# A change to a kernel

A Trainium2 kernel in raw Bass. Each change is traced through the code before it is run; then its result is given, and at the end why.

## The inputs

From the reference program:

~~~python
kernel_name = 'mk_gnn_preln_d4_gnn_r16_704b61'
~~~

The reference program's inputs, by name, type and shape:

~~~text
x: float32 [512, 512]
src: int32 [16384]
dst: int32 [16384]
edge_type_2: int32 [16384]
edge_weight: float32 [16384]
node_vec1: float32 [512, 1]
L0_gnn_W_gcn: float32 [2, 512, 512]
L0_gnn_b_gcn: float32 [2, 512]
L0_gnn_W_mlp: float32 [2, 512, 512]
L0_gnn_b_mlp: float32 [2, 512]
L1_gnn_f_w1: float32 [64, 16]
L1_gnn_f_b1: float32 [16]
L1_gnn_f_w2: float32 [16, 16]
L1_gnn_f_b2: float32 [16]
L1_gnn_s1_w: float32 [4, 16, 512]
L1_gnn_s1_b: float32 [4, 512]
L1_gnn_b1_w: float32 [4, 16, 512]
L1_gnn_b1_b: float32 [4, 512]
L1_gnn_wq: float32 [4, 512, 512]
L1_gnn_bq: float32 [4, 512]
L1_gnn_wk: float32 [4, 512, 512]
L1_gnn_bk: float32 [4, 512]
L1_gnn_wv: float32 [4, 512, 512]
L1_gnn_bv: float32 [4, 512]
L1_gnn_wo: float32 [4, 512, 512]
L1_gnn_bo: float32 [4, 512]
L1_gnn_s2_w: float32 [4, 16, 512]
L1_gnn_s2_b: float32 [4, 512]
L1_gnn_b2_w: float32 [4, 16, 512]
L1_gnn_b2_b: float32 [4, 512]
L1_gnn_m_w1: float32 [4, 512, 512]
L1_gnn_m_b1: float32 [4, 512]
L1_gnn_m_w2: float32 [4, 512, 512]
L1_gnn_m_b2: float32 [4, 512]
L2_gnn_W: float32 [512, 512]
L2_gnn_b: float32 [512]
L2_gnn_diffusion_weights: float32 [4]
L3_gnn_basis1: float32 [30, 512, 512]
L3_gnn_att1: float32 [2, 30]
L3_gnn_gate_w1: float32 [2, 512, 1]
L3_gnn_root1: float32 [512, 512]
L3_gnn_bias1: float32 [512]
L3_gnn_basis2: float32 [30, 512, 512]
L3_gnn_att2: float32 [2, 30]
L3_gnn_gate_w2: float32 [2, 512, 1]
L3_gnn_root2: float32 [512, 512]
L3_gnn_bias2: float32 [512]
~~~

## The kernel

This version passes the check below. Parts that the changes do not touch are left out, as marked.

~~~python
from contextlib import ExitStack
import concourse.bass as bass
from concourse import mybir
ALU = mybir.AluOpType
ACT = mybir.ActivationFunctionType
AX = mybir.AxisListType
F32 = mybir.dt.float32
F32R = mybir.dt.float32r
I32 = mybir.dt.int32
I16 = mybir.dt.int16
U8 = mybir.dt.uint8
P = 128
NODES = 512
D = 512
NT = NODES // P
# ... lines 16 to 33 left out
HEADS = 4
DH = D // HEADS
BLOCKS = 4
FREQS = 32
PERIOD = 16
COND = 16
BASES = 30
QUADS = 4
STRIPS = 4
STRIP = P // STRIPS
GROUPS = 4
ROWS_IN_GROUP = STRIPS
RUN = GROUPS * ROWS_IN_GROUP
SET_ROWS = QUADS * RUN
LAYER_SETS = D // SET_ROWS
SETS = 2 * LAYER_SETS
BLOCK_SETS = 2
EARLY_SETS = 6
PASS_GROUPS = NODES // P * GROUPS
QSLOTS = 3
# ... lines 54 to 59 stand in the diff
MAGIC = 1.5 * 2 ** 23
TURN = 6.283185
class Tiles:
    def __init__(self, names, base, banks=None):
        self.at = {n: j for j, n in enumerate(names)}
        self.base, self.n, self.banks = base, len(names), banks
        self.end = base + len(names)
    def bank(self, name):
        return self.banks[name] if self.banks else self.at[name] % RING
def l1_order():
    ln = lambda s, t: [("S" + s, t), ("B" + s, t)]
    scores = lambda h: [("s", h, j) for j in range(NT)]
    PT = lambda h: [("PT", h, m) for m in range(NT)]
    o = ln("a", 0) + ln("a", 1) + [("Ta", 0)] + ln("a", 2) + [("Ta", 1), ("v", 0)] + ln("a", 3)
    o += [("Ta", 2), ("v", 1), ("Ta", 3)]
    o += [("q", 0), ("k", 0), ("v", 2)] + scores(0) + [("q", 1), ("k", 1)]
    for h in range(1, HEADS):
        o += PT(h - 1) + ([("v", 3)] if h == 1 else []) + scores(h) + [("PV", h - 1)]
        if h + 1 < HEADS:
            o += [("q", h + 1), ("k", h + 1)]
    o += PT(HEADS - 1) + [("PV", HEADS - 1)]
    o += [("o", 0), ("o", 1)] + ln("b", 0) + ln("b", 1) + [("o", 2), ("Tb", 0), ("Tb", 1)] + ln("b", 2)
    o += [("o", 3)] + ln("b", 3) + [("Tb", 2), ("Tb", 3)]
    o += [("M", m) for m in range(KT)] + [("X", t) for t in range(NT)]
    return o
def program(nc, x_d, src_d, dst_d, type_d, w_d, noise_d, l0, l1, l2, l3, out_d, mix_d, ct_d, x_s):
    top = ExitStack()
    with top:
        def sb(name, shape, dt=F32, ctx=top):
            return ctx.enter_context(nc.sbuf_tensor(name, shape, dt))
# ... lines 90 to 103 stand in the diff
        n3 = Tiles([("T", t) for t in range(4)]
                   + [n for l in range(2) for n in [("g", l)] + [("Z", l, r, t) for r in range(2) for t in range(4)]
                      + [("R", l, t) for t in range(4)]], n2.end)
        def highs(names, base):
            return {n: base + j for j, n in enumerate(names)}, base + len(names)
        hi0, e = highs([n for n in n0.at if n[0] in ("T", "V", "Y", "G", "U") or n[:2] == ("H", 0)], 0)
        HI1 = e
        names1 = [n for n in order1 if n[0] in ("Ta", "v", "q", "k", "PT", "PV", "Tb", "M")]
        hi1 = {n: j for j, n in enumerate(names1)}
        PERH = len(names1)
        hi2, e = highs([n for n in n2.at if n[0] == "T" or n[1] < STEPS], HI1 + BLOCKS * PERH)
        hi3, e = highs([n for n in n3.at if n[0] in ("T", "Z") or (n[0] == "R" and n[1] == 0)], e)
        x = sb("x", [P, NT, D])
        mask = sb("mask", [P, NT, NODES])
        xn0 = mask
        adj = sb("adj", [P, NT, NODES], U8)
        ident = sb("ident", [P, P])
        ones = sb("ones", [P, P])
        sel = sb("sel", [P, 7, P], F32R)
        stk = sb("stk", [P, NODES], F32R)
# ... lines 124 to 132 left out
        mv = sb("mv", [P, NT, 2])
        ve = sb("ve", [P, NT])
        rstd = sb("rstd", [P, NT])
        pace = sb("pace", [P, 64])
        nmean = sb("nmean", [P, NT])
# ... lines 138 to 228 left out
        hv = sb("hv", [P, 2, D], ctx=ec)
        slope = sb("slope", [P, 2, D], ctx=ec)
        ln_c = sb("ln_c", [P, NT, NODES], ctx=ec)
# ... lines 232 to 235 left out
        xl = sb("xl", [P, NT, D], ctx=c1)
# ... lines 237 to 273 left out
        ring = top.enter_context(nc.psum_tensor("ring", [P, RING, 512], F32))
# ... lines 275 to 286 left out
        tile_taken = sem("tile_taken")
# ... lines 288 to 303 left out
        ct_stored = sem("ct_stored")
# ... lines 305 to 318 left out
        cnt_act = sem("cnt_act")
# ... lines 320 to 328 left out
        ln_rstd = sem("ln_rstd")
        ln_xn = sem("ln_xn")
# ... lines 331 to 334 left out
        xl_ready = sem("xl_ready")
# ... lines 336 to 360 left out
        def last_use(w):
            if w < W1:
                return n0.base + n0.at[(("V", 3), ("Y", 3), ("U", 3), ("H", 1, 3))[w]]
            if w < W2:
                i, j = divmod(w - W1, 6)
                return n1.base + i * PER + n1.at[(("v", "q", "k", "o", "M", "X")[j], 3)]
# ... lines 367 to 381 left out
        def set_rows(t):
            if isinstance(t, int) and t < LAYER_SETS:
                return 0, t * SET_ROWS
            return 1, (t - LAYER_SETS) * SET_ROWS
        def quad_place(t, k):
            if isinstance(t, int) and t < EARLY_SETS:
# ... lines 388 to 391 left out
        def pass_quad(k):
            held = mask if k == QSLOTS else quad[:, k, :, :]
            return held[0:QUADS * BASES, :, :]
        @block.sync
        def _(sp):
# ... lines 397 to 420 left out
            vecs = [l0["b_mlp"][0:1], l0["b_gcn"][1:2], l0["b_mlp"][1:2]]
            vecs += [b.rearrange("(a d) -> a d", a=1) for b in (l2["b"], l3["bias"][0], l3["bias"][1])]
            for j, v in zip((0, 2, 3, 4, 5, 6), vecs):
# ... lines 424 to 431 left out
            assert n_small[0] == SMALL
            def load_cond(b, n, ready):
                if ready is not None:
# ... lines 435 to 443 left out
            def load_group(t, k):
                if not isinstance(t, int) or t >= EARLY_SETS:
# ... lines 446 to 479 left out
            for r in range(2):
                sp.dma_start(ct_d[r], CT[r][:]).then_inc(ct_stored, 16)
# ... lines 482 to 486 left out
            sp.wait_ge(tile_taken, n0.end)
            sp.dma_start(rows(x_s), x[:]).then_inc(x_stored, 16)
            def block_loads(i, nxt, last):
# ... lines 490 to 502 left out
                if last:
                    sp.wait_ge(tile_taken, n1.base + i * PER + n1.at[("PT", HEADS - 1, NT - 1)] + 1)
# ... lines 505 to 514 left out
            sp.wait_ge(tile_taken, n2.base)
# ... lines 516 to 523 left out
            for t in range(NT):
                sp.wait_ge(tile_taken, n3.base + n3.at[("R", 1, t)] + 1)
# ... lines 526 to 528 left out
        def _(pool):
# ... lines 530 to 535 left out
            for clear in (ident, ones, half, zero_l):
                v = clear[:].bitcast(F32) if clear is zero_l else clear[:]
                last = g.memset(v, 1.0 if clear is ones else -0.5 if clear is half else 0.0)
# ... lines 539 to 562 left out
            for l in range(2):
                for r in range(2):
                    c = slice(0, WINDOW - STRIP // 2) if r == 0 else slice(WINDOW - STRIP // 2, WINDOW)
                    last = g.tensor_scalar(att_shift[0:QUADS * BASES, l, c], iota[0:QUADS * BASES, c], place[0:QUADS * BASES, r:r + 1],
                                           att[0:QUADS * BASES, l, r:r + 1], ALU.is_equal, ALU.mult)
# ... lines 568 to 591 left out
            def inverse_root(n, t):
                pool.wait_ge(ln_var, n + 1)
                g.tensor_tensor(rstd[:, t:t + 1], ve[:, t:t + 1], half[:, 0:1], ALU.pow).then_inc(ln_rstd, 1)
            pool.wait_ge(const_ready, 3)
            pool.wait_ge(ln_var, NT)
            g.tensor_tensor(rstd[:], ve[:], half[:], ALU.pow).then_inc(ln_rstd, NT)
            pool.wait_ge(ln_rstd, NT)
            g.tensor_tensor(nmean[:], mv[:, :, 0], rstd[:], ALU.mult).then_inc(mean_step, 1)
            pool.wait_ge(mean_step, 1)
            g.tensor_scalar(nmean[:], nmean[:], -1.0, None, ALU.mult).then_inc(ln_xn, NT)
            pool.wait_ge(marks_made, 1)
            low_weight(0, slot(0))
            low_weight(1, slot(1))
            pool.wait_ge(deg_step, 1)
            g.tensor_tensor(dg[:, 2, :], dg[:, 1, :], half[:], ALU.pow).then_inc(deg_pool, 1)
            low_weight(2, slot(2))
            for j in range(NT):
                pool.wait_ge(tile_taken, n0.base + n0.at[("C", j)] + 1)
                g.tensor_scalar(both[:, j, :], both[:, j, :], 1.0, None, ALU.min).then_inc(adj_step, 1)
                pool.wait_ge(adj_step, 2 * j + 1)
                d = both[:, j, j * P:(j + 1) * P]
# ... lines 613 to 621 stand in the diff
                for t in range(NT):
                    inverse_root(i * 8 + (12 + t), t)
                for j in (5, 6):
                    low_weight(i * 6 + (W1 + j), j % 3)
                for t in range(NT):
                    inverse_root(i * 8 + (16 + t), t)
            with pool.Fori(0, BLOCKS) as i:
                block_lows(i)
            for t in range(NT):
                inverse_root(44 + t, t)
            for w in (W3, W3 + 1):
                low_weight(w, slot(w))
            for t in range(NT):
                inverse_root(48 + t, t)
            for w in range(W3 + 2, W3 + 6):
                low_weight(w, slot(w))
        @block.scalar
        def _(act):
            a = nc.scalar
            def load_weight(s, source, freed=None):
                if freed is not None:
# ... lines 643 to 658 left out
            def bank(T, name):
                return ring[:, T.bank(name), :]
            def high(T, base, name, out, func=ACT.Copy, **kw):
                act.wait_ge(tile_ready, base + (T.at[name] + 1))
                src = bank(T, name)
# ... lines 664 to 676 left out
            act.wait_ge(tile_ready, pre.base + pre.at["tab"] + 1)
            a.activation(vals[:, :, 1].bitcast(F32R), ring[:, pre.bank("tab"), 3 * P:4 * P], ACT.Copy).then_inc(whi_ready, 1)
# ... lines 679 to 683 left out
            def distance(s, n, e, count):
                act.wait_ge(onehot_used, n + 1)
                a.activation(ohs[:, s, :], iota[:], ACT.Abs, bias=minus_srcT[:, e]).then_inc(distance_ready, count)
            def same_source(s, n, count):
                act.wait_ge(distance_ready, n + 1)
                a.activation(ohs[:, s, :], ohs[:, s, :].bitcast(F32), ACT.Relu, bias=1.0, scale=-1.0).then_inc(src_ready, count)
# ... lines 690 to 737 left out
            act.wait_ge(ln_xn, NT)
            for t in range(NT):
                a.activation(xn0[:, t, :], x[:, t, :], ACT.Relu, bias=nmean[:, t:t + 1], scale=rstd[:, t:t + 1]).then_inc(h0_hi, 1)
# ... lines 741 to 745 left out
            for t in range(NT):
                high(n0, n0.base, ("T", t), hb_h[0][:, :, t * P:(t + 1) * P])
            hw(1)
            act.wait_ge(emb_step, 4)
            a.activation(rnd[:], noise[:], ACT.Sin, scale=TURN).then_inc(emb_act, 1)
            hw(2)
            for m in range(KT):
                high(n0, n0.base, ("V", m), hb_h[1][:, m, :])
            lw(3)
            act.wait_ge(tile_taken, n0.base + n0.at["z1"] + 1)
            a.activation(sil[0][:], sil[1][:], ACT.Exp, scale=-1.0).then_inc(emb_act, 1)
            for m in range(NT):
                act.wait_ge(deg_step, 7 + m)
                a.activation(An_h[:, m, :], Araw[:, m, :], ACT.Copy).then_inc(deg_act, 1)
            take_set(NT)
            for t in range(NT):
                high(n0, n0.base, ("Y", t), hb_h[0][:, t, :])
            lw(4)
            def log_counts(j):
                act.wait_ge(cnt_step, 2 * j + 2)
                a.activation(ln_c[:, j, :], ln_c[:, j, :], ACT.Ln).then_inc(cnt_act, 1)
            def leak(l, t):
                act.wait_ge(tile_ready, n0.base + n0.at[("H", l, t)] + 1)
# ... lines 769 to 774 stand in the diff
                a.activation(hb_h[1][:, t, :], hv[:, t % 2, :], ACT.Copy).then_inc(hi_ready, 1)
            for m in range(KT):
                high(n0, n0.base, ("G", m), hb_h[0][:, m, :])
            hw(3)
            log_counts(0)
            log_counts(1)
            for m in range(KT):
                high(n0, n0.base, ("U", m), hb_h[1][:, m, :])
                if m + 2 < NT:
                    log_counts(m + 2)
            lw(5)
# ... lines 786 to 794 stand in the diff
                    high(n1, b, name, out, func)
                def hwi(j):
                    high_weight(j % 3, i * 2 + (W1 + j) // 3)
                def lwi(j, freed):
                    source = weight_source(W1 + 6 * i + j) if last else block_weight(i + j // 6, j % 6)
                    load_weight(j % 3, source, freed)
                def after(name):
                    return b + (n1.at[name] + 1)
                def exps(h):
                    pr = probs_of[h % 2]
                    for j in range(NT):
                        act.wait_ge(tile_taken, after(("s", h, j)))
                        a.activation(pr[:, j, :], pr[:, j, :], ACT.Exp, bias=nmin[:, h % 2, j:j + 1], scale=-1.0,
                                     accum_out=rsum[:, h % 2, j:j + 1]).then_inc(exp_ready, 1)
                def norm_rows(s, t):
                    hi(("T" + s, t), yT_h[:, :, t * P:(t + 1) * P])
                def value(t):
                    hi(("v", t), vm_h[:, t, :])
                def query(h):
                    hi(("q", h), qk_h[:, 0, :])
# ... lines 815 to 824 left out
                def scale_probs(h):
                    act.wait_ge(rden_ready, i * (2 * HEADS) + (2 * h + 2))
                    pr = probs_of[h % 2]
                    for j in range(NT):
                        a.activation(pr[:, j, :], pr[:, j, :], ACT.Copy, scale=rden[:, h % 2, j:j + 1]).then_inc(probs_ready, 1)
# ... lines 830 to 870 left out
                for m in range(KT):
                    hi(("M", m), vm_h[:, m, :], ACT.Relu)
# ... lines 873 to 881 left out
            for t in range(NT):
                high(n2, n2.base, ("T", t), y2T_h[:, :, t * P:(t + 1) * P])
# ... lines 884 to 887 left out
            for k in range(1, STEPS):
                hw(W3 + k - 1)
                for t in range(NT):
                    high(n2, n2.base, ("A", k, t), cur_h[:, k % 2, t, :], ACT.Identity, scale=rinv[:, t:t + 1])
# ... lines 892 to 897 left out
            for t in range(NT):
                high(n3, n3.base, ("T", t), hT_h[0][:, :, t * P:(t + 1) * P])
            for l in range(2):
                act.wait_ge(tile_ready, n3.base + n3.at[("g", l)] + 1)
                a.activation(ge[:], ring[:, n3.bank(("g", l)), 0:2 * NT], ACT.Exp, scale=-1.0).then_inc(gate_exp, 1)
                act.wait_ge(gate_step, l + 1)
                for r in range(2):
                    for t in range(NT):
                        high(n3, n3.base, ("Z", l, r, t), Z_h[:, r, t, :], ACT.Identity,
                             scale=gate[:, 2 * t + r:2 * t + r + 1])
                    if l == 0:
                        lw(W3 + 3 + r)
                if l == 0:
                    hw(W3 + 3)
                    for m in range(KT):
                        high(n3, n3.base, ("R", 0, m), hT_h[1][:, m, :], ACT.Relu)
# ... lines 914 to 918 left out
        def _(dve):
# ... lines 920 to 922 left out
            def bank(T, name):
                return ring[:, T.bank(name), :]
            def ready(T, base, name):
                dve.wait_ge(tile_ready, base + (T.at[name] + 1))
            def taken(T, base, name):
                dve.wait_ge(tile_taken, base + (T.at[name] + 1))
            def low(T, base, name, hi_count, out, hi, func=None, scalar=None):
                dve.wait_ge(hi_ready, hi_count + 1)
                src = bank(T, name)
                if len(out.shape) == 3:
                    src = src.rearrange("p (a b) -> p a b", a=out.shape[1])
                if func is None:
                    v.tensor_tensor(out, src, f(hi), ALU.subtract).then_inc(tile_taken, 1)
                else:
                    v.scalar_tensor_tensor(out, src, scalar, f(hi), func, ALU.subtract).then_inc(tile_taken, 1)
# ... lines 938 to 941 left out
            def norm_stats(src, t, n):
                v.bn_stats(stats[:, t, :], src).then_inc(ln_stats, 1)
                dve.wait_ge(ln_stats, n + 1)
                hold()
                v.bn_aggr(mv[:, t, :], stats[:, t, :]).then_inc(ln_mv, 1)
                dve.wait_ge(ln_mv, n + 1)
                v.tensor_scalar(ve[:, t:t + 1], mv[:, t, 1:2], EPS, None, ALU.add).then_inc(ln_var, 1)
            def normalise(out, src, t, n):
                dve.wait_ge(ln_rstd, n + 1)
                v.tensor_scalar(out, src, mv[:, t, 0:1], rstd[:, t:t + 1], ALU.subtract, ALU.mult).then_inc(ln_xn, 1)
# ... lines 952 to 955 left out
            v.tensor_scalar(turn_f[:], turn_no[:], 1.0, None, ALU.mult)
# ... lines 957 to 960 left out
            for r in range(2):
                last = v.tensor_scalar(place[:, r:r + 1], quadno[:], float(GROUPS), float(GROUPS - 1 + r * (STRIP // 2) - CENTRE), ALU.mult, ALU.add)
            last.then_inc(att_step, 1)
            dve.wait_ge(table_ready, 1)
            v.scalar_tensor_tensor(turn_of[:, 2, :], turn_of[:, 0, :], BODY - 1.0, turn_of[:, 1, :], ALU.is_le, ALU.mult
# ... lines 966 to 976 left out
            v.tensor_tensor(turn_hit[:], tile_hit[:].unsqueeze(2).broadcast_to([P, HALVES, TURNS]),
                            turn_of[:, 2, :].unsqueeze(1).broadcast_to([P, HALVES, TURNS]), ALU.mult).then_inc(table_ready, 1)
            v.tensor_copy(half_hit[:], tile_hit[:].unsqueeze(2).broadcast_to([P, HALVES, TURNS])).then_inc(table_ready, 1)
            dve.wait_ge(whi_ready, 1)
            ready(pre, pre.base, "tab")
            tab = bank(pre, "tab")
            v.tensor_scalar(minus_srcT[:], tab[:, 0:P], -1.0, float(CENTRE), ALU.mult, ALU.add)
# ... lines 984 to 986 left out
            v.tensor_tensor(vals[:, :, 3], tab[:, 3 * P:4 * P], vals[:, :, 1], ALU.subtract).then_inc(tile_taken, 1)
            ready(pre, pre.base, "flag")
            hits = bank(pre, "flag")
            v.scalar_tensor_tensor(unit_none[:], hits[:, 4:8:2], 0.0, last_turn[:].broadcast_to([P, 2]), ALU.is_equal, ALU.mult
                                   ).then_inc(unit_step, 1)
            dve.wait_ge(unit_step, 3)
            v.scalar_tensor_tensor(unit_hit[:, 1:3], hits[:, 0:4:2], 1.0, unit_none[:], ALU.min, ALU.max).then_inc(tile_taken, 1)
            ready(pre, pre.base, "rank")
            rank = bank(pre, "rank")
            v.tensor_scalar(unit_rank[:], rank[:, 0:2], float(CENTRE + 1), None, ALU.subtract).then_inc(unit_step, 1)
            v.scalar_tensor_tensor(unit_first[:], rank[:, 2:4], 1.0, first_code[:], ALU.is_equal, ALU.mult).then_inc(tile_taken, 1)
            dve.wait_ge(unit_step, 4)
            for c in range(2):
                v.tensor_scalar(unit_at[:, c, :], iota[:, 0:UNITS], unit_rank[:, c:c + 1], f(unit_hit[:, c + 1:c + 2]), ALU.is_equal, ALU.mult)
                if c == 0:
                    taken(pre, pre.base, "rank")
                    v.tensor_scalar(unit_code[:], unit_first[:], turn_f[:], None, ALU.add).then_inc(unit_step, 1)
            dve.wait_ge(unit_step, 5)
            v.tensor_tensor(unit_codes[:], unit_code[:].unsqueeze(2).broadcast_to([P, 2, WORD]),
                            unit_scale[:].unsqueeze(1).broadcast_to([P, 2, WORD]), ALU.mult).then_inc(unit_step, 1)
            ready(pre, pre.base, "words")
            v.tensor_copy(words[:], bank(pre, "words")[0:1, 0:WORDS + 1]).then_inc(tile_taken, 1)
            dve.wait_ge(tile_taken, pre.end)
            dve.drain().then_inc(flags_ready, 1)
            def selectors():
                v.tensor_scalar(selv[:, 1, :, :], selv[:, 0, :, :], 0.0, None, ALU.is_ge).then_inc(sel_step, 1)
                dve.wait_ge(sel_step, 1)
                v.scalar_tensor_tensor(sel[:].rearrange("p a b -> p (a b)"), selv[:, 0, :, :].rearrange("p a b -> p (a b)"), 1.0,
                                       selv[:, 1, :, :].rearrange("p a b -> p (a b)"), ALU.is_le, ALU.mult).then_inc(sel_step, 1)
                v.tensor_scalar(rowno[:], rowno[:], 1, None, ALU.bitwise_and).then_inc(sel_step, 1)
                dve.wait_ge(sel_step, 3)
                v.tensor_scalar(minus_odd[:], rowno[:], -1.0, None, ALU.mult).then_inc(sel_step, 1)
                ready(n0, n0.base, "vecs")
                gates = bank(n0, "vecs")[:, 0:4 * KT].rearrange("p (l r k) -> p l k r", l=2, r=2)
                bias = bank(n0, "vecs")[:, 4 * KT:5 * KT].unsqueeze(2).broadcast_to([P, KT, 2])
                v.tensor_copy(gwh[:], gates).then_inc(sel_step, 1)
                v.tensor_copy(bgh[:], bias).then_inc(sel_step, 1)
                dve.wait_ge(sel_step, 6)
                v.tensor_tensor(gwl[:], gates, f(gwh[:]), ALU.subtract).then_inc(sel_step, 1)
                v.tensor_tensor(bgl[:], bias, f(bgh[:]), ALU.subtract).then_inc(tile_taken, 1)
                taken(n0, n0.base, "vecs")
                dve.drain().then_inc(sel_step, 1)
            def bias_of_rows():
                ready(n0, n0.base, "c0")
                v.tensor_tensor(bias_raw[0:2, :], bias_raw[0:2, :], bank(n0, "c0")[0:2, :], ALU.add).then_inc(tile_taken, 1)
                taken(n0, n0.base, "c0")
                v.tensor_copy(bias_rows[:], bias_raw[:]).then_inc(sel_step, 1)
                dve.wait_ge(sel_step, 9)
                v.scalar_tensor_tensor(bias_rows[:], f(bias_rows[:]), minus_odd[:], bias_raw[:], ALU.mult, ALU.add).then_inc(sel_step, 1)
            def angles():
                dve.wait_ge(const_ready, 3)
                dve.wait_ge(small_loaded, 16 * SMALL)
                v.tensor_scalar(noise[:], noise[:], freq[:], 1.0 / PERIOD, ALU.mult, ALU.mult).then_inc(emb_step, 1)
                dve.wait_ge(emb_step, 1)
                v.tensor_scalar(noise[:], noise[:], quarter[:], None, ALU.add).then_inc(emb_step, 1)
                dve.wait_ge(emb_step, 2)
                v.tensor_scalar(rnd[:], noise[:], MAGIC, MAGIC, ALU.add, ALU.subtract).then_inc(emb_step, 1)
                dve.wait_ge(emb_step, 3)
                v.tensor_tensor(noise[:], noise[:], rnd[:], ALU.subtract).then_inc(emb_step, 1)
            def silu_argument():
                ready(n0, n0.base, "z1")
                v.tensor_scalar(sil[1][:], bank(n0, "z1")[0:COND, :], fb1[:], None, ALU.add).then_inc(tile_taken, 1)
            def silu():
                dve.wait_ge(emb_act, 2)
                v.tensor_scalar(sil[0][:], sil[0][:], 1.0, None, ALU.add).then_inc(emb_step, 1)
# ... lines 1052 to 1054 left out
                v.tensor_tensor(sil[0][:], sil[0][:], sil[1][:], ALU.mult).then_inc(emb_step, 1)
            def stack_conditioning():
                xn_c = selv[:, 0, 0:NT, :].rearrange("p a b -> p (a b)")
                ready(n0, n0.base, "z2")
                v.tensor_scalar(xn_c, bank(n0, "z2"), cb[:], None, ALU.add).then_inc(tile_taken, 1)
                taken(n0, n0.base, "z2")
                v.tensor_copy(stk[:], xn_c).then_inc(emb_step, 1)
                dve.wait_ge(emb_step, 8)
                v.scalar_tensor_tensor(stk[:], f(stk[:]), minus_low[:], xn_c, ALU.mult, ALU.add).then_inc(emb_step, 1)
            def split_cond(n, count):
# ... lines 1065 to 1067 left out
                v.scalar_tensor_tensor(cond[:, 2 * n:2 * n + 2, :], f(cond[:, 2 * n:2 * n + 2, :]), minus_loww[:], craw[:],
                                       ALU.mult, ALU.add).then_inc(cond_ready, 1)
# ... lines 1070 to 1073 left out
            def destination(half, s, e):
                at = iota[:, bass.ds(half * HALF, HALF)]
                out = ohd[:, s, :, :].rearrange("p a (b d) -> p (a b) d", b=2)
                return v.scalar_tensor_tensor(out, at.unsqueeze(1).broadcast_to([P, 4, HALF]), dstT[:, e],
                                              vals[:, e, :].rearrange("p a b -> p (a b)").unsqueeze(2).broadcast_to([P, 4, HALF]),
                                              ALU.is_equal, ALU.mult)
            def evict(m, r, done):
# ... lines 1081 to 1083 left out
                v.tensor_tensor(Araw[c, m, :], ring[HALF:P, 2 * r + 1:2 * r + 2, :], Araw[c, m, :], ALU.add).then_inc(half_dve, 1)
# ... lines 1085 to 1122 left out
            for t in range(NT):
                dve.wait_ge(ln_stats, t + 1)
                v.bn_aggr(mv[:, t, :], stats[:, t, :]).then_inc(ln_mv, 1)
            dve.wait_ge(ln_mv, NT)
            v.tensor_scalar(ve[:], mv[:, :, 1], EPS, None, ALU.add).then_inc(ln_var, NT)
# ... lines 1128 to 1143 left out
            for t in range(NT):
                c = slice(t * P, (t + 1) * P)
                low_of(("T", t), hb_l[0][:, :, c], hb_h[0][:, :, c])
            angles()
            selectors()
            ready(n0, n0.base, "deg")
            v.tensor_copy(dg[:, 0, :], bank(n0, "deg")[:, 0:2 * NT:2]).then_inc(tile_taken, 1)
            taken(n0, n0.base, "deg")
            v.tensor_scalar(dg[:, 1, :], dg[:, 0, :], 1e-37, None, ALU.max).then_inc(deg_step, 1)
            dve.wait_ge(deg_pool, 1)
            v.scalar_tensor_tensor(dg[:, 3, :], dg[:, 0, :], 0.0, dg[:, 2, :], ALU.is_gt, ALU.mult).then_inc(deg_step, 1)
            dve.wait_ge(deg_step, 2)
            for j in range(NT):
                v.tensor_scalar(diag[:, j, :], ident[:], dg[:, 3, j:j + 1], None, ALU.mult).then_inc(deg_step, 1)
            for m in range(KT):
                low_of(("V", m), hb_l[1][:, m, :], hb_h[1][:, m, :])
            ready(n0, n0.base, "dinv")
            v.tensor_copy(D2[:], bank(n0, "dinv")).then_inc(tile_taken, 1)
            taken(n0, n0.base, "dinv")
            for m in range(NT):
                v.scalar_tensor_tensor(Araw[:, m, :], Araw[:, m, :], dg[:, 3, m:m + 1], D2[:], ALU.mult, ALU.mult).then_inc(deg_step, 1)
            silu_argument()
            bias_of_rows()
            for m in range(NT):
                dve.wait_ge(deg_act, m + 1)
                v.tensor_tensor(An_l[:, m, :], Araw[:, m, :], f(An_h[:, m, :]), ALU.subtract).then_inc(deg_step, 1)
            for t in range(2):
                low_of(("Y", t), hb_l[0][:, t, :], hb_h[0][:, t, :])
            silu()
            for t in range(2, NT):
                low_of(("Y", t), hb_l[0][:, t, :], hb_h[0][:, t, :])
            stack_conditioning()
            def counts(j):
                ready(n0, n0.base, ("C", j))
                C = bank(n0, ("C", j))
                v.tensor_scalar(mask[:, j, :], C, 0.0, NOEDGE, ALU.is_equal, ALU.mult).then_inc(cnt_step, 1)
# ... lines 1180 to 1191 stand in the diff
                dve.wait_ge(leaky_ready, 4 * l + t + 1)
            for t in range(NT):
                leaky(0, t)
                dve.wait_ge(hi_ready, hi0[("H", 0, t)] + 1)
                v.tensor_tensor(hb_l[1][:, t, :], hv[:, t % 2, :], f(hb_h[1][:, t, :]), ALU.subtract).then_inc(tile_taken, 1)
                v.tensor_tensor(CT[0][:, t, :], Csum[:, t, :], CT[1][:, t, :], ALU.subtract).then_inc(ct_ready, 1)
            split_cond(0, 0)
            for m in range(KT):
                low_of(("G", m), hb_l[0][:, m, :], hb_h[0][:, m, :])
            dve.wait_ge(emb_step, 9)
            counts(0)
            counts(1)
            for m in range(KT):
                low_of(("U", m), hb_l[1][:, m, :], hb_h[1][:, m, :])
                if m + 2 < NT:
# ... lines 1207 to 1231 stand in the diff
                def lo(name, out, hi, **kw):
                    low(n1, b, name, hb + hi1[name], out, hi, **kw)
                def stats_of(n, name, t):
                    taken(n1, b, (name, t))
                    norm_stats(xl[:, t, :], t, n)
                def conditioned(s, t):
                    n = i * 8 + (8 + 4 * "ab".index(s) + t)
                    dve.wait_ge(ln_mv, n + 1)
                    ready(n1, b, ("S" + s, t))
                    v.scalar_tensor_tensor(yp[:, t, :], xl[:, t, :], mv[:, t, 0:1], bank(n1, ("S" + s, t)), ALU.subtract,
                                           ALU.mult).then_inc(tile_taken, 1)
                    dve.wait_ge(ln_rstd, n + 1)
                    taken(n1, b, ("S" + s, t))
                    ready(n1, b, ("B" + s, t))
                    v.scalar_tensor_tensor(yp[:, t, :], yp[:, t, :], rstd[:, t:t + 1], bank(n1, ("B" + s, t)), ALU.mult,
                                           ALU.add).then_inc(tile_taken, 1)
                def transposed(s, t):
                    c = slice(t * P, (t + 1) * P)
                    lo(("T" + s, t), yT_l[:, :, c], yT_h[:, :, c])
                def value(t):
                    lo(("v", t), vm_l[:, t, :], vm_h[:, t, :])
                def residual(name, t):
                    ready(n1, b, (name, t))
                    v.tensor_tensor(xl[:, t, :], xl[:, t, :], bank(n1, (name, t)), ALU.add).then_inc(tile_taken, 1)
                def masked(h):
                    if h == 1:
                        dve.wait_ge(x_stored, 16)
                    for j in range(NT):
                        ready(n1, b, ("s", h, j))
                        hold()
                        v.tensor_tensor_reduce(out=probs_of[h % 2][:, j, :], in0=bank(n1, ("s", h, j)), in1=mask[:, j, :],
                                               scale=-SCALE, scalar=3e38, op0=ALU.add, op1=ALU.min,
                                               accum_out=nmin[:, h % 2, j:j + 1]).then_inc(tile_taken, 1)
                def inverse_sums(h):
# ... lines 1266 to 1269 left out
                    v.tensor_tensor(rden[:, h % 2, :], rden[:, h % 2, :], hasedge[:], ALU.mult).then_inc(rden_ready, 1)
# ... lines 1271 to 1285 left out
                v.scalar_tensor_tensor(brow[:], f(brow[:]), minus_odd[:], braw[:], ALU.mult, ALU.add).then_inc(brow_ready, 1)
# ... lines 1287 to 1334 left out
            dve.wait_ge(tile_taken, n2.base)
            dve.wait_ge(x_loaded, 32)
            for t in range(NT):
                v.tensor_tensor(x[:, t, :], x[:, t, :], xl[:, t, :], ALU.add).then_inc(l2_step, 1)
            dve.wait_ge(ln_rstd, 44)
            for t in range(NT):
                dve.wait_ge(l2_step, STEPS + t + 1)
                norm_stats(x[:, t, :], t, 44 + t)
            for t in range(NT):
                normalise(y2[:, t, :], x[:, t, :], t, 44 + t)
                dve.wait_ge(ln_xn, 2 * NT + t + 1)
                v.tensor_scalar(y2[:, t, :], y2[:, t, :], 0.0, None, ALU.max).then_inc(y_ready, 1)
            v.tensor_copy(adj_r[:], adj[:]).then_inc(l2_step, 1)
            for t in range(NT):
                c = slice(t * P, (t + 1) * P)
                low(n2, n2.base, ("T", t), hi2[("T", t)], y2T_l[:, :, c], y2T_h[:, :, c])
            base = STEPS + NT + 1
            for t in range(NT):
                dve.wait_ge(hi_ready, hi2[("A", 0, t)] + 1)
                v.tensor_scalar(acc2[:, t, :], bank(n2, ("A", 0, t)), dw[:, 0:1], None, ALU.mult).then_inc(l2_step, 1)
                low(n2, n2.base, ("A", 0, t), hi2[("A", 0, t)], cur_l[:, 0, t, :], cur_h[:, 0, t, :])
            for k in range(1, STEPS + 1):
                for t in range(NT):
# ... lines 1358 to 1363 left out
                    ins = v.scalar_tensor_tensor(acc2[:, t, :], bank(n2, name), rdw[:, k - 1, t:t + 1], acc2[:, t, :], ALU.mult, ALU.add)
                    if k < STEPS:
                        ins.then_inc(l2_step, 1)
                        low(n2, n2.base, name, hi2[name], cur_l[:, k % 2, t, :], cur_h[:, k % 2, t, :], func=ALU.mult,
                            scalar=rinv[:, t:t + 1])
                    else:
                        ins.then_inc(tile_taken, 1)
            for t in range(NT):
                taken(n2, n2.base, ("A", STEPS, t))
                v.scalar_tensor_tensor(x[:, t, :], acc2[:, t, :], 0.0, x[:, t, :], ALU.max, ALU.add).then_inc(l2_step, 1)
            base += 4 * STEPS
            for t in range(NT):
                dve.wait_ge(l2_step, base + t + 1)
                norm_stats(x[:, t, :], t, 48 + t)
            for t in range(NT):
                normalise(y3[:, t, :], x[:, t, :], t, 48 + t)
                dve.wait_ge(ln_xn, 3 * NT + t + 1)
                v.tensor_scalar(y3[:, t, :], y3[:, t, :], 0.0, None, ALU.max).then_inc(y_ready, 1)
            for t in range(NT):
                c = slice(t * P, (t + 1) * P)
                low(n3, n3.base, ("T", t), hi3[("T", t)], hT_l[0][:, :, c], hT_h[0][:, :, c])
# ... lines 1385 to 1387 left out
            for l in range(2):
                dve.wait_ge(gate_exp, l + 1)
                v.tensor_scalar(gate[:], ge[:], 1.0, None, ALU.add).then_inc(tile_taken, 1)
                taken(n3, n3.base, ("g", l))
                v.reciprocal(gate[:], gate[:]).then_inc(gate_step, 1)
                dve.wait_ge(gate_step, l + 1)
                for r in range(2):
                    for t in range(NT):
                        name = ("Z", l, r, t)
                        low(n3, n3.base, name, hi3[name], Z_l[:, r, t, :], Z_h[:, r, t, :], func=ALU.mult,
                            scalar=gate[:, 2 * t + r:2 * t + r + 1])
                for t in range(NT):
                    name = ("R", l, t)
                    if l == 0:
                        low(n3, n3.base, name, hi3[name], hT_l[1][:, t, :], hT_h[1][:, t, :], func=ALU.max, scalar=0.0)
                    else:
                        ready(n3, n3.base, name)
                        v.tensor_tensor(x[:, t, :], x[:, t, :], bank(n3, name), ALU.add).then_inc(tile_taken, 1)
        @block.tensor
        def _(pe):
# ... lines 1408 to 1414 stand in the diff
                return ring[:, T.bank(name), :]
            def taken(T, base, name):
                pe.wait_ge(tile_taken, base + (T.at[name] + 1))
            def multiply(out, pairs):
                for n, (l, r) in enumerate(pairs):
                    last = te.matmul(out, l, r, start=n == 0, stop=n == len(pairs) - 1)
                return last
            def three(lh, ll, rh, rl):
                return [(lh, rh), (lh, rl), (ll, rh)]
            def cols(ap, k, m):
                return ap[:, k, m * P:(m + 1) * P]
            def bias_to_rows(j, rows_ap):
                return (sel[:, j, :], rows_ap[:])
            def bias_to_columns(j, rows_ap, m):
                return (rows_ap[:, m * P:(m + 1) * P], sel[:, j:j + 1, :].broadcast_to([P, NT, P]))
            def transposes(out, ins):
                for n, ap in enumerate(ins):
                    last = te.transpose(out[:, n * P:(n + 1) * P], ap, ident[:])
                return last
            def mix_group(t, k):
# ... lines 1435 to 1452 left out
            transposes(ring[:, pre.bank("tab"), :], [efl[:, 0, :], efl[:, 1, :], efl[:, 2, :], ewt[:]]).then_inc(tile_ready, 1)
            pe.wait_ge(unit_step, 2)
            pe.wait_ge(ones_ready, 1)
            out = ring[:, pre.bank("flag"), :]
# ... lines 1457 to 1465 left out
            taken(pre, pre.base, "flag")
            out = ring[:, pre.bank("rank"), :]
# ... lines 1468 to 1470 left out
            out = ring[0:1, pre.bank("words"), :]
# ... lines 1472 to 1555 left out
            for t in range(NT):
                pe.wait_ge(h0_hi, t + 1)
                transposes(begin(n0, B, ("T", t)), [cols(xn0, t, k) for k in range(KT)]).then_inc(tile_ready, 1)
            pe.wait_ge(small_loaded, 16 * SMALL)
            te.transpose(begin(n0, B, "vecs")[:, 0:VECS * KT], vec_rows[:], ident[0:VECS * KT, 0:VECS * KT]).then_inc(tile_ready, 1)
# ... lines 1561 to 1565 left out
            taken(n0, B, ("T", NT - 1))
            for m in range(KT):
                out = begin(n0, B, ("V", m))
# ... lines 1569 to 1571 left out
            out = begin(n0, B, "deg")
# ... lines 1573 to 1576 left out
            for m in range(KT):
                out = ring[:, n0.bank(("V", m)), :]
# ... lines 1579 to 1582 left out
            out = begin(n0, B, "dinv")
# ... lines 1584 to 1587 left out
            te.matmul(begin(n0, B, "z1")[0:COND, :], fw1[:], rnd[:], start=True, stop=True).then_inc(tile_ready, 1)
# ... lines 1589 to 1592 left out
            multiply(begin(n0, B, "c0")[0:2, :], [p for k in range(KT) for p in three(bgh[:, k, :], bgl[:, k, :], wh[s][:, k, :], wl[s][:, k, :])]
                     ).then_inc(tile_ready, 1)
            mix_groups(1)
            taken(n0, B, ("V", KT - 1))
# ... lines 1597 to 1603 left out
            taken(n0, B, ("Y", NT - 1))
            for t in range(NT):
                tile0(("H", 0, t), [bias_to_rows(0, bias_rows)] + products(An_h, An_l, t, hb_h[0], hb_l[0]))
            mix_groups(1)
            taken(n0, B, ("H", 0, NT - 1))
            for m in range(KT):
                tile0(("G", m), products(hb_h[1], hb_l[1], m, An_h, An_l))
            mix_groups(1)
            counts(0)
            counts(1)
            s = slot(2)
            pe.wait_ge(weight_lo, 3)
            taken(n0, B, ("G", KT - 1))
            for m in range(KT):
                tile0(("U", m), [bias_to_columns(2, bias_rows, m)] + products(wh[s], wl[s], m, hb_h[0], hb_l[0]))
                if m + 2 < NT:
                    counts(m + 2)
            s = slot(3)
            mix_groups(1)
            pe.wait_ge(weight_lo, 4)
            taken(n0, B, ("U", KT - 1))
# ... lines 1625 to 1631 stand in the diff
                def weight(j):
                    pe.wait_ge(weight_lo, i * 6 + (W1 + j + 1))
                    return wh[j % 3], wl[j % 3]
                def done(name):
                    taken(n1, b, name)
                def tile(name, pairs):
                    multiply(begin(n1, b, name), pairs).then_inc(tile_ready, 1)
                def condition(s, t):
                    n = "ab".index(s)
                    if t == 0:
                        pe.wait_ge(cond_ready, i * 2 + (n + 1))
                    tile(("S" + s, t), [(stk[:, t * P:(t + 1) * P], cond[:, 2 * n, :])])
                    tile(("B" + s, t), [(stk[:, t * P:(t + 1) * P], cond[:, 2 * n + 1, :])])
                def transpose_rows(s, t):
                    done(("B" + s, t))
                    out = begin(n1, b, ("T" + s, t))
                    transposes(out, [cols(yp, t, k) for k in range(KT)]).then_inc(tile_ready, 1)
                def part(out, pairs, first=False, last=False):
                    for n, (l, r) in enumerate(pairs):
                        ins = te.matmul(out, l, r, start=first and n == 0, stop=last and n == len(pairs) - 1)
                    return ins
                def rows_product(name, t, lh, ll, w, bias):
                    tile((name, t), [bias_to_rows(bias, brow)] + [p for k in range(KT) for p in
                         three(cols(lh, k, t), cols(ll, k, t), w[0][:, k, :], w[1][:, k, :])])
                def columns_product(name, m, w, rh, rl, bias):
                    tile((name, m), [bias_to_columns(bias, brow, m)] + [p for k in range(KT) for p in
                         three(cols(w[0], k, m), cols(w[1], k, m), rh[:, k, :], rl[:, k, :])])
                def value(t, w):
                    done(("Ta", t))
                    out = begin(n1, b, ("v", t))
# ... lines 1662 to 1675 left out
                def probs_T(h):
                    for m in range(NT):
                        if m == 0:
                            pe.wait_ge(probs_ready, i * 16 + (4 * h + 4))
                        out = begin(n1, b, ("PT", h, m))
                        transposes(out, [cols(probs_of[h % 2], j, m) for j in range(NT)]).then_inc(tile_ready, 1)
                def mean_value(h):
                    out = begin(n1, b, ("PV", h))
# ... lines 1684 to 1690 left out
                def hidden(m, half, w):
                    out = begin(n1, b, ("M", m)) if half == 0 else bank_of(("M", m))
# ... lines 1693 to 1698 left out
                def bank_of(name):
                    return ring[:, n1.bank(name), :]
# ... lines 1701 to 1737 left out
                for t in range(2):
                    outs[t] = begin(n1, b, ("o", t))
# ... lines 1740 to 1771 left out
                for t in range(NT):
                    out = begin(n1, b, ("X", t))
# ... lines 1774 to 1785 left out
            for t in range(NT):
                pe.wait_ge(y_ready, t + 1)
                transposes(begin(n2, B, ("T", t)), [cols(y2, t, k) for k in range(KT)]).then_inc(tile_ready, 1)
# ... lines 1789 to 1791 left out
            for t in range(NT):
                taken(n2, B, ("T", t))
# ... lines 1794 to 1796 left out
            for k in range(1, STEPS + 1):
                c = (k - 1) % 2
                mix_group(SETS - (2 if k == 1 else 1), (3, 0, 1)[k - 1])
                taken(n2, B, ("A", k - 1, NT - 1))
# ... lines 1801 to 1806 left out
            for t in range(NT):
                pe.wait_ge(y_ready, NT + t + 1)
                transposes(begin(n3, B, ("T", t)), [cols(y3, t, k) for k in range(KT)]).then_inc(tile_ready, 1)
            for l in range(2):
                h, hl = hT_h[l], hT_l[l]
                taken(n3, B, ("T", NT - 1) if l == 0 else ("R", 0, KT - 1))
# ... lines 1813 to 1827 left out
                taken(n3, B, ("Z", l, 1, NT - 1))
# ... lines 1829 to 1845 left out
_L3 = [f"{n}{l}" for l in (1, 2) for n in ("basis", "att", "gate_w", "root", "bias")]
_INS = (["x", "src", "dst", "edge_type_2", "edge_weight", "node_vec1"] + [f"L0_gnn_{n}" for n in _L0]
        + [f"L1_gnn_{n}" for n in _L1] + [f"L2_gnn_{n}" for n in _L2] + [f"L3_gnn_{n}" for n in _L3])
def kernel(**inputs):
# ... lines 1850 to 1866 left out
    l3 = {n: [d[f"L3_gnn_{n}{l}"] for l in (1, 2)] for n in ("basis", "att", "gate_w", "root", "bias")}
# ... lines 1868 to 1870 left out
~~~

## The check

Each version is built for the chip and then run in the instruction-level simulator with its race detector on. The run must end, and the outputs must be finite and agree with the reference within bounds. A version can fail by a data race, a semaphore race, a deadlock, NaN or inf, wrong values, a read of memory that it has not written, or a refusal by the build. The simulator fills memory that was never written with NaN and refuses most reads of bytes that still belong to an earlier tile.

## Change 1, to the kernel above

~~~diff
--- before.py
+++ after.py
@@ -54,6 +54,8 @@
 WINDOW = GROUPS - 1 + STRIP
 STEPS = 3
 RING = 7
+ENTRY_X = (4, 5, 7, 9)
+ENTRY_XL = (6, 8, 10, 11)
 EPS = 1e-5
 SCALE = DH ** -0.5
 NOEDGE = -1e30
@@ -90,14 +92,15 @@
         def sem(name):
             return top.enter_context(nc.semaphore(name))
         pre = Tiles(["tab", "flag", "rank", "words"], 0, {"tab": 4, "flag": 5, "rank": 6, "words": 5})
-        n0 = Tiles([("T", t) for t in range(4)] + ["vecs", "deg"] + [("V", m) for m in range(4)] + ["dinv", "z1", "c0"]
+        n0_names = ([("T", t) for t in range(4)] + ["vecs", "deg"] + [("V", m) for m in range(4)] + ["dinv", "z1", "c0"]
                    + [("Y", t) for t in range(4)] + ["z2"] + [("H", 0, t) for t in range(4)] + [("G", t) for t in range(4)]
                    + [("C", 0), ("C", 1), ("U", 0), ("C", 2), ("U", 1), ("C", 3), ("U", 2), ("U", 3)]
-                   + [("H", 1, t) for t in range(4)], pre.end)
+                   + [("H", 1, t) for t in range(4)])
+        n0 = Tiles(n0_names, pre.end)
         n0.banks = {n: (j + 4) % RING for n, j in n0.at.items()}
         order1 = l1_order()
         n1 = Tiles(order1, n0.end)
-        assert n1.n % RING == 0
+        assert n1.n % RING == 0 and (n0.bank(n0_names[-1]) + 1) % RING == 0
         PER = n1.n
         n2 = Tiles([("T", t) for t in range(4)] + [("A", k, t) for k in range(STEPS + 1) for t in range(4)],
                    n1.base + BLOCKS * PER)
@@ -613,9 +616,13 @@
                 g.tensor_tensor(d, d, ident[:], ALU.add).then_inc(adj_step, 1)
             for w in range(3, W1 + 1):
                 low_weight(w, slot(w))
-            for t in range(NT):
-                inverse_root(NT + 2 * t, t)
-                inverse_root(NT + 2 * t + 1, t)
+            for t in range(NT + 1):
+                if t < NT:
+                    inverse_root(ENTRY_X[t], t)
+                    pool.wait_ge(ln_rstd, ENTRY_X[t] + 1)
+                    g.tensor_scalar(nmean[:, t:t + 1], mv[:, t, 0:1], rstd[:, t:t + 1], -1.0, ALU.mult, ALU.mult).then_inc(ln_xn, 1)
+                if t:
+                    inverse_root(ENTRY_XL[t - 1], t - 1)
             def block_lows(i):
                 for j in (1, 2, 3, 4):
                     low_weight(i * 6 + (W1 + j), j % 3)
@@ -769,6 +776,9 @@
                 if t >= 2 or l:
                     act.wait_ge(leaky_ready, 4 * l + t - 1)
                 a.activation(slope[:, t % 2, :], bank(n0, ("H", l, t)), ACT.Copy, scale=0.01).then_inc(slope_ready, 1)
+            def block_input(t):
+                act.wait_ge(ln_xn, NT + t + 1)
+                a.activation(xl[:, t, :], x[:, t, :], ACT.Relu, bias=nmean[:, t:t + 1], scale=rstd[:, t:t + 1]).then_inc(xl_ready, 1)
             for t in range(NT):
                 leak(0, t)
                 act.wait_ge(leaky_ready, t + 1)
@@ -786,9 +796,13 @@
             take_set(NT + 1)
             hw(4)
             for t in range(NT):
-                leak(1, t)
                 act.wait_ge(adj_step, 2 * t + 2)
                 a.activation(adj[:, t, :], both[:, t, :], ACT.Copy, accum_out=rowsum[:, 0, t:t + 1]).then_inc(row_sums, 1)
+            for t in range(NT):
+                leak(1, t)
+                if t:
+                    block_input(t - 1)
+            block_input(NT - 1)
             def block_highs(i, last):
                 b = i * PER + n1.base
                 def hi(name, out, func=ACT.Copy):
@@ -1180,12 +1194,6 @@
                 v.tensor_scalar(ln_c[:, j, :], C, 1.0, None, ALU.max).then_inc(cnt_step, 1)
                 v.reduce_max(rowsum[:, 1, j:j + 1], C, AX.X).then_inc(row_tops, 1)
                 v.tensor_tensor(both[:, j, :], C, Csum[:, j, :], ALU.add).then_inc(tile_taken, 1)
-            def block_input(t):
-                normalise(xl[:, t, :], x[:, t, :], t, NT + 2 * t)
-                dve.wait_ge(ln_xn, NT + t + 1)
-                v.tensor_scalar(xl[:, t, :], xl[:, t, :], 0.0, None, ALU.max).then_inc(xl_ready, 1)
-                dve.wait_ge(xl_ready, t + 1)
-                norm_stats(xl[:, t, :], t, NT + 2 * t + 1)
             def leaky(l, t):
                 dve.wait_ge(slope_ready, 4 * l + t + 1)
                 v.tensor_tensor(hv[:, t % 2, :], bank(n0, ("H", l, t)), slope[:, t % 2, :], ALU.max).then_inc(leaky_ready, 1)
@@ -1207,25 +1215,27 @@
                     counts(m + 2)
             dve.wait_ge(row_tops, NT)
             v.tensor_scalar(hasedge[:], rowsum[:, 1, :], 1.0, None, ALU.min)
-            for t in range(NT):
-                leaky(1, t)
-                v.tensor_tensor(x[:, t, :], x[:, t, :], hv[:, t % 2, :], ALU.add).then_inc(tile_taken, 1)
-                if t:
-                    block_input(t - 1)
-                else:
-                    for j in range(NT):
-                        dve.wait_ge(cnt_act, j + 1)
-                        v.scalar_tensor_tensor(mask[:, j, :], ln_c[:, j, :], 1.0 / SCALE, mask[:, j, :], ALU.mult, ALU.add)
-                taken(n0, n0.base, ("H", 1, t))
-                norm_stats(x[:, t, :], t, NT + 2 * t)
-            block_input(NT - 1)
+            for j in range(NT):
+                dve.wait_ge(cnt_act, j + 1)
+                v.scalar_tensor_tensor(mask[:, j, :], ln_c[:, j, :], 1.0 / SCALE, mask[:, j, :], ALU.mult, ALU.add)
             split_cond(1, 1)
-            dve.wait_ge(ct_stored, 32)
             dve.wait_ge(row_sums, NT)
             v.reciprocal(rinv[:], rowsum[:, 0, :]).then_inc(cnt_step, 1)
             dve.wait_ge(cnt_step, 2 * NT + 1)
             for k in range(STEPS):
                 v.tensor_scalar(rdw[:, k, :], rinv[:], dw[:, k + 1:k + 2], None, ALU.mult).then_inc(l2_step, 1)
+            def block_input_stats(t):
+                dve.wait_ge(xl_ready, t + 1)
+                norm_stats(xl[:, t, :], t, ENTRY_XL[t])
+            for t in range(NT):
+                leaky(1, t)
+                v.tensor_tensor(x[:, t, :], x[:, t, :], hv[:, t % 2, :], ALU.add).then_inc(tile_taken, 1)
+                taken(n0, n0.base, ("H", 1, t))
+                norm_stats(x[:, t, :], t, ENTRY_X[t])
+                if t:
+                    block_input_stats(t - 1)
+            block_input_stats(NT - 1)
+            dve.wait_ge(ct_stored, 32)
             with dve.Fori(0, BLOCKS) as i:
                 b = i * PER + n1.base
                 hb = i * PERH + HI1
@@ -1408,7 +1418,7 @@
             te = nc.tensor
             def begin(T, base, name):
                 j = T.at[name]
-                if j >= RING or not isinstance(base, int):
+                if j >= RING or T is n1:
                     pe.wait_ge(tile_taken, base + (j - RING + 1))
                 elif j == 0:
                     pe.wait_ge(tile_taken, base)
@@ -1625,7 +1635,6 @@
             for t in range(NT):
                 tile0(("H", 1, t), [bias_to_rows(3, bias_rows)] + products(hb_h[1], hb_l[1], t, wh[s], wl[s]))
             assert not early
-            pe.wait_ge(tile_taken, n1.base)
             pe.wait_ge(emb_step, 9)
             def attention_block(i):
                 b = i * PER + n1.base
~~~

### Trace

1. The diff in order.
 - New tuples `ENTRY_X = (4, 5, 7, 9)` and `ENTRY_XL = (6, 8, 10, 11)`.
 - `n0_names` is factored out, and an assert on the last n0 bank is added.
 - Pool: the entry roots are renumbered, and `nmean[:, t]` is written with `ln_xn` +1.
 - ACT: new `block_input` writes `xl` and increments `xl_ready`. The `adj` copies move before `leak(1, t)`.
 - DVE: the old `block_input` is removed. The mask loop, `split_cond(1, 1)`, `rinv` and `rdw` move before `leaky(1, t)`, and `ct_stored` is waited on last.
 - PE: `begin` always waits on a bank for n1, and `pe.wait_ge(tile_taken, n1.base)` is removed.

2. Do the numbers match DVE's order? The DVE loop runs norm x0 (4), x1 (5), xl0 (6), x2 (7), xl1 (8), x3 (9), xl2 (10), xl3 (11). `norm_stats` waits on `ln_stats` and `ln_mv` at n+1, and the initial phase leaves 4 in each. Each wait therefore meets its own increment. Pool runs X0 4, X1 5, XL0 6, X2 7, XL1 8, X3 9, XL2 10, XL3 11, so `ln_var` ≥ n+1 also matches. The total of 12 fits the block's first index, 8 + 4 for "b", as before. `conditioned("a", t)` waits for 9+t, and xl0..3 are counts 7, 9, 11, 12, each no larger than its wait of 9, 10, 11, 12.

3. `ln_xn`: the initial Pool op gives 4 and four `nmean` ops give 5..8. ACT waits for NT+t+1 = 5..8. The later y2 code waits for `2 * NT + t + 1` from 9. The old `normalise` also added four, so the total is unchanged. Only Pool increments it in this phase, and DVE reaches its own increments after the `xl_ready` chain. No other increment can meet these waits.

4. Is `rstd[:, t]` or `nmean[:, t]` overwritten while ACT reads it? Pool writes the XL root for t only after `ln_var` ≥ ENTRY_XL[t]+1. DVE gives that after `dve.wait_ge(xl_ready, t + 1)`, which follows ACT's read. The older reads in the `xn0` activations precede `leak(1, 0)` on ACT's strict FIFO, and `slope_ready` feeds DVE before `ln_var` 5. On Pool, the root is followed by `pool.wait_ge(ln_rstd, ENTRY_X[t] + 1)` before `rstd` is read. The Trainium skill's GPSIMD page asks for such a wait only across cores.

5. Are `mv[:, t]` and `ve[:, t]` safe? Pool reads `ve` in the X root and `mv[:, t, 0:1]` for `nmean`. DVE rewrites them for xl t only after `xl_ready` t+1, which needs `ln_xn` NT+t+1, the completion of that Pool read. That closes both.

6. Operands: Pool's `tensor_scalar` has an SBUF input, a [P, 1] scalar and an immediate, computing mean·rstd·(-1). ACT's Relu takes `bias` and `scale` pointers exactly as `xn0` does, and relu(x·r − m·r) is the old value. ACT reads `x[:, t]` after DVE wrote it: `taken(n0, n0.base, ("H", 1, t))` precedes `norm_stats`, which leads through Pool to ACT. `masked(1)` waits for `x_stored`, and DVE has also already seen `xl_ready` 4.

7. Could the ACT write of `xl` land on an early buffer still in use? `xl` lives in `c1`, while `hv`, `slope` and `ln_c` live in `ec`, so overlap is possible. `ln_c` is read in the mask loop before norm x0, so it is ordered. PE operands of H(1, t+1) are finished, because `leak(1, t + 1)` precedes `block_input(t)` on ACT. `hv` slot 1 could be in use by `leaky(1, 1)` as xl0 is written, but the earlier version wrote xl0 before `leaky(1, 3)` wrote slot 1, so those two regions had to be disjoint there. For xl1 against slot 0 the placement lines are left out, and the printed code shows no overlap. CT storage was still in flight when the old code wrote `xl`, so that relation is unchanged.

8. `ct_stored` now comes after `rinv` and `rdw`. Their readers are in layer 2, so they outlive the early context. The wait still precedes `yp`, and ACT's first block write `yT_h` needs `Ta`, hence `yp`, so it stays behind the wait.

9. Can the moved waits cycle? ACT `adj` waits for `adj_step` 2t+2, up to 8. Pool needs `tile_taken` for C(3), which DVE gives in the U loop before anything new. ACT's `log_counts` are done before `adj`, so `cnt_act` 4 arrives. `row_sums` 4 then releases DVE's reciprocal, and `cnt_step` 2·4+1 is unchanged. DVE does not need `leak(1, 0)` before this, and ACT does not need DVE's `leaky(1, 0)` before `adj`. `split_cond(1, 1)` has its load wait in left-out lines, as has the SP order around `tile_taken, n0.end`. No printed line makes that load depend on H(1).

10. The pipelined loop. ACT `leak(1, 1)` needs `leaky_ready` 4. `block_input(0)` needs `ln_xn` 5, from Pool after `ln_var` 5, from DVE after `leaky(1, 0)`. DVE goes on to x1 using `slope_ready` 6, which ACT issued before `block_input(0)`, then waits for `xl_ready` 1. Middle trip: `leak(1, 2)` needs `leaky_ready` 5, already given, and `block_input(1)` needs `ln_xn` 6 from X1. Last: `leak(1, 3)` needs 6, `block_input(2)` needs 7 and `block_input(3)` needs 8 from X3. Pool's X3 root follows XL1, whose `ln_var` 9 comes from DVE before x3. There is no cycle.

11. PE banks. n0 has 4+2+4+3+4+1+4+4+8+4 = 38 names, and the last bank is (37+4) % 7 = 6, so the assert holds. n1 tile j uses bank j % 7, and n0's last seven (C3, U2, U3, H0..H3) have banks 0..6. j = 0 waits for base−6, the count at which C3 is taken, and j = 6 waits for base, at which H3 is taken. DVE's take order C0 C1 U0 C2 U1 C3 U2 U3 H0.. equals the index order. For H, both bank readers finish before the take: `slope_ready` covers ACT, and `leaky_ready` 4+t+1 is waited on before `x += hv`. No PSUM collision arises. Later blocks have PER % 7 = 0.

12. Did the removed PE wait guard operands? Sa and Ba read `stk`, guarded by `emb_step` 9, and `cond`, guarded by `cond_ready`. `Ta` waits for `done(("B" + s, t))`, hence for `yp`. SP's store keeps its own `tile_taken, n0.end` wait.

13. No fault is established. The riskiest access is ACT's `xl` write with `nmean` and `rstd` as operands, closed by `act.wait_ge(ln_xn, NT + t + 1)` and by DVE's `xl_ready` wait. Left over are the unseen placement of `xl` and the load behind `split_cond(1, 1)`. The forecast is that the version passes.

Verdict before the run: it passes the check (chance of passing: 80 in 100).

### Result

The version passed the check.

## Why change 1 passed

A near version deadlocked:

~~~text
DeadlockException: Deadlock detected!
simulate(): machine quiescent with 28 timeline(s) still parked — deadlock:
  core 0 I-214: parked on SemWait { wait: SyncWait { sync_type: semaphore, id: 111, ant_name: Some("tile_taken"), wait_mode: sem_ge_imm, wait_value: Some(42), wait_reg: None }, receive_overhead_ns: 0 }
  core 0 I-2589: parked on SemWait { wait: SyncWait { sync_type: semaphore, id: 161, ant_name: Some("ln_xn"), wait_mode: sem_ge_imm, wait_value: Some(6), wait_reg: None }, receive_overhead_ns: 8 }
[cut]
~~~

From that version to this one:

~~~diff
--- before.py
+++ after.py
@@ -55,4 +55,6 @@
 STEPS = 3
 RING = 7
+ENTRY_X = (4, 5, 7, 9)
+ENTRY_XL = (6, 8, 10, 11)
 EPS = 1e-5
 SCALE = DH ** -0.5
@@ -617,9 +619,9 @@
             for t in range(NT + 1):
                 if t < NT:
-                    inverse_root(NT + 2 * t, t)
-                    pool.wait_ge(ln_rstd, NT + 2 * t + 1)
+                    inverse_root(ENTRY_X[t], t)
+                    pool.wait_ge(ln_rstd, ENTRY_X[t] + 1)
                     g.tensor_scalar(nmean[:, t:t + 1], mv[:, t, 0:1], rstd[:, t:t + 1], -1.0, ALU.mult, ALU.mult).then_inc(ln_xn, 1)
                 if t:
-                    inverse_root(NT + 2 * t - 1, t - 1)
+                    inverse_root(ENTRY_XL[t - 1], t - 1)
             def block_lows(i):
                 for j in (1, 2, 3, 4):
@@ -1225,10 +1227,10 @@
             def block_input_stats(t):
                 dve.wait_ge(xl_ready, t + 1)
-                norm_stats(xl[:, t, :], t, NT + 2 * t + 1)
+                norm_stats(xl[:, t, :], t, ENTRY_XL[t])
             for t in range(NT):
                 leaky(1, t)
                 v.tensor_tensor(x[:, t, :], x[:, t, :], hv[:, t % 2, :], ALU.add).then_inc(tile_taken, 1)
                 taken(n0, n0.base, ("H", 1, t))
-                norm_stats(x[:, t, :], t, NT + 2 * t)
+                norm_stats(x[:, t, :], t, ENTRY_X[t])
                 if t:
                     block_input_stats(t - 1)
~~~

The easiest place to break is the numbering of the `norm_stats` calls. Each waits for `ln_stats` and `ln_mv` at n+1, so n must equal the number of earlier calls, the first four included. That rule comes from the code. DVE's new order is x0, x1, xl0, x2, xl1, x3, xl2, xl3, and `ENTRY_X = (4, 5, 7, 9)` with `ENTRY_XL = (6, 8, 10, 11)` numbers it 4 to 11 without a gap. Pool uses the same tuples, so each `ln_var` wait names the entry just produced.

The near version had this order with the old numbers: `norm_stats(x[:, t, :], t, NT + 2 * t)` gives x1 n = 6. DVE then waits for `ln_stats` 7, while only 4 + 2 = 6 `bn_stats` have been issued, and the next stands behind the wait. DVE's own wait is in the cut part of the message, so this park is likely rather than shown. Pool waits for `ln_var` 7 with 5 reached, so its second `nmean` never runs and `ln_xn` stays at 5. The message shows the consequence: I-2589 parked on `ln_xn` 6, which is ACT's `block_input(1)`. I-214 waits for `tile_taken` 42, which is `n0.end` (4 + 38), reached only when H(1, 3) is taken.

The trace in hindsight. The forecast was right. Step 2 decided it by listing DVE's order against the two tuples; step 10 followed the same numbers through ACT and Pool and found no cycle. The bank and count arithmetic of step 11 also recounts correctly: 38 names, last bank 6, first n1 wait 36. 

Step 7 rested on left-out placement lines for `xl1` against slot 0 of `hv`, and step 9 on left-out lines for the load behind `split_cond(1, 1)`. The pass shows that neither failed in the simulator; it does not show the placement itself, and a run on the chip is not run.

To carry over. When a software-pipelined loop changes the order of calls that wait on absolute counts of a shared semaphore, list the calls in their new issue order and check that each index equals the number of earlier increments, on the waiting engines too.
